# A change to a kernel

A Trainium2 kernel in raw Bass. Each change is traced through the code before it is run; then its result is given, and at the end why.

## The inputs

From the reference program:

~~~python
kernel_name = 'mk_xattn_ffn_d4_seqx_r8_7de162'
~~~

The reference program's inputs, by name, type and shape:

~~~text
x: float32 [16, 64, 256]
ctx_2048: float32 [16, 64, 256]
L0_xattn_w: float32 [256]
L0_xattn_u: float32 [256]
L0_ffn_W_gate: float32 [16, 256]
L0_ffn_W_qkv: float32 [768, 256]
L1_xattn_wq: float32 [256, 256]
L1_xattn_bq: float32 [256]
L1_xattn_wkv: float32 [512, 256]
L1_xattn_bkv: float32 [512]
L1_xattn_wp: float32 [256, 256]
L1_xattn_bp: float32 [256]
L1_ffn_input2: float32 [256, 256]
L1_ffn_scale: float32 []
L1_ffn_scale1: float32 []
L2_ffn_w_gate_up: float32 [2048, 256]
L2_ffn_w_proj: float32 [256, 1024]
L3_ffn_gate_w: float32 [8, 256]
L3_ffn_w1: float32 [8, 896, 256]
L3_ffn_w2: float32 [8, 256, 896]
L3_ffn_w3: float32 [8, 896, 256]
~~~

## The kernel

This version passes the check below. Parts that the changes do not touch are left out, as marked.

~~~python
from contextlib import ExitStack
import concourse.bass as bass
from concourse import mybir
F32 = mybir.dt.float32
BF16 = mybir.dt.bfloat16
I32 = mybir.dt.int32
U32 = mybir.dt.uint32
ALU = mybir.AluOpType
ACT = mybir.ActivationFunctionType
AX = mybir.AxisListType
P = 128
B, T, D = 16, 64, 256
N = B * T
NT = N // P
# ... lines 15 to 22 left out
UNITS = N // DH
# ... lines 24 to 34 left out
SLOTS = (2 * N + E8 * (P - 1)) // P
ROWS8 = 2 * N + SLOTS * P
STAGES = 8
# ... lines 38 to 40 left out
    def link(self, ins):
        self.n = self.n + 1
        ins.then_inc(self.sem, 1)
        self.eng.wait_ge(self.sem, self.n)
def program(nc, x, ctx_2048, ctx_channels, L0_xattn_w, L0_xattn_u, L0_ffn_W_gate, L0_ffn_W_qkv, L1_xattn_wq, L1_xattn_bq,
            L1_xattn_wkv, L1_xattn_bkv, L1_xattn_wp, L1_xattn_bp, L1_ffn_input2, L1_ffn_scale, L1_ffn_scale1,
            L2_ffn_w_gate_up, L2_ffn_w_proj, L3_ffn_gate_w, L3_ffn_experts, out):
    with ExitStack() as ctx:
# ... lines 49 to 58 left out
        X = sb("X", [P, NT * D])
        XN = sb("XN", [P, NT * D])
# ... lines 61 to 90 left out
        def ps(b, lo=0, hi=512):
            return bank[b // 2][:, 512 * (b % 2) + lo:512 * (b % 2) + hi]
        C = carve(NT * D)
        CT = carve(KC, N)
        XT = carve(KC, N)
# ... lines 96 to 114 left out
        x_done = sem("residual_tiles_done")
        s_out = sem("out_stored")
        s_turn, s_turned = sem("turned_in_psum"), sem("turned_ready")
        TURN = {n: 2 * KC * j for j, n in enumerate(("wkv", "att0", "att1", "att1out", "tern", "moe"))}
# ... lines 119 to 124 left out
        DEC, O, G, A, E, A2, E2, EV2, PS_, QS_, EV, DEN, NUM = ([carve(N + 4) for _ in range(KC)] for _ in range(13))
        wqs = carve(4, 4)
        top[0] = after_raw
        QT = carve(KC, N)
# ... lines 129 to 132 left out
        KT = wide[:, 0:KC * N].rearrange("p (a b) -> p a b", a=KC)
        V = wide[:, KC * N:KC * N + NT * D].rearrange("p (a b) -> p a b", a=NT)
        wide_at = [KC * N + NT * D]
# ... lines 136 to 160 left out
        cpart = [carve(N * D // P, dt=BF16, at=N * D // P // 2 * j) for j in range(3)]
        crest = carve(N * D // P // 2, at=N * D // P // 2 * 3)
        qpart = [carve(N * D // P, dt=BF16) for j in range(3)]
        qrest = [carve(D) for _ in range(2)]
        PT5 = [carve(N) for j in range(4)]
        f8a, f8b = carve(N), carve(N)
        q1T = carve(KC, N, dt=BF16)
# ... lines 168 to 172 left out
        q1 = wide[:, 2 * N:3 * N].bitcast(BF16)
# ... lines 174 to 176 left out
        OALL = [wide[:, N * (2 + j):N * (3 + j)].rearrange("p (q d) -> p q d", d=D) for j in range(2)]
        NUM5 = [wide[:, at + D * j:at + D * j + D] for at in (4 * N, 0) for j in range(2)]
        DEN5 = [wide[:, at + 2 * D + D * j:at + 3 * D + D * j] for at in (4 * N, 0) for j in range(2)]
# ... lines 180 to 206 left out
        XT6 = carve(KC, N)
        x6rest = carve(KC, N)
        x6 = [carve(KC, N, dt=BF16) for _ in range(3)]
# ... lines 210 to 222 left out
        XT8 = wide[:, 0:KC * N].rearrange("p (c t) -> p c t", c=KC)
        at8 = [KC * N]
# ... lines 225 to 235 left out
        cnt_b = small(NT * E8 // 2).bitcast(BF16)
        before = small(P // 2).bitcast(BF16)
        onesb = small(P // 2).bitcast(BF16)
# ... lines 239 to 245 left out
        weight8 = sb("weight8", [P, 2, NT])
# ... lines 247 to 253 left out
        YG = region[:, 0:2 * NT * D].rearrange("p (k t d) -> p k t d", k=2, t=NT)
# ... lines 255 to 265 left out
        xn_dram = nc.dram_tensor("norm_rows", (N, D), F32, kind="Internal").ap()
        ys_dram = nc.dram_tensor("choice_results", (ROWS8, D), F32, kind="Internal").ap()
        s_moe = Signals("moe_")
        def tile_stats(e, s, i):
            e.wait_ge(x_done, NT * (s - 1) + i + 1)
            e.bn_stats(stats[:, 6 * i:6 * i + 6], X[:, D * i:D * i + D])
        def vec_norm(e, ch, s, first=0):
            if s and s != 5:
                e.wait_ge(x_done, NT * s)
            for i in range(first, NT):
                if s == 5:
                    e.wait_ge(x_done, NT * (s - 1) + i + 1)
                last = e.bn_stats(stats[:, 6 * i:6 * i + 6], X[:, D * i:D * i + D])
# ... lines 279 to 284 left out
        def norm_tiles(e, s, lo, hi):
            e.wait_ge(s_rstd, NT * s + hi)
            for i in range(lo, hi):
                e.tensor_scalar(XN[:, D * i:D * i + D], X[:, D * i:D * i + D], meanvar[:, 2 * i:2 * i + 1],
                                rstd[:, i:i + 1], ALU.subtract, ALU.mult).then_inc(s_xn, 1)
        def norm_variance(e, ch, s, lo, hi, first=None):
            for i in range(lo if first is None else first, hi):
                last = e.bn_stats(stats[:, 6 * i:6 * i + 6], X[:, D * i:D * i + D])
# ... lines 293 to 300 left out
        def quantise(e, ch, src, dst, sc):
            ch.link(e.tensor_reduce(sc[:, 0:1], src, AX.X, ALU.max, apply_absolute_value=True))
# ... lines 303 to 333 left out
        def pool_attention(e, ch, s):
# ... lines 335 to 354 left out
            else:
# ... lines 356 to 369 left out
                for i in range(NT):
                    xi = X[:, D * i:D * i + D]
                    e.tensor_tensor(xi, xi, bprow, ALU.add).then_inc(s_att["bias_added"], 1)
        def pe_attention(e, s, token_to_channel, turn_half, project_half):
# ... lines 374 to 388 left out
            def key_value(i):
# ... lines 390 to 394 left out
                if i == 0:
                    e.wait_ge(s_turned, TURN["att0"] + KC)
                    e.wait_ge(x_done, NT)
# ... lines 398 to 501 left out
        def act_attention(e, ch, s, leave, turned, leave_half):
# ... lines 503 to 514 left out
            def key_T(i):
# ... lines 516 to 518 left out
                e.activation(kTs, ps(4 + i % 2, 320, 320 + P), ACT.Copy).then_inc(s_att["key_T_ready"], 1)
            def probs(i):
# ... lines 521 to 523 left out
                e.activation(PR[i % 2], SS[i % 2], ACT.Exp, scale=HD ** -0.5).then_inc(s_att["probs_ready"], 1)
            def value_blocks(i):
# ... lines 526 to 535 left out
                for b in range(2):
                    for h2 in range(2):
# ... lines 538 to 543 left out
                        last = e.activation(dst, src, ACT.Copy)
                last.then_inc(s_att["value_blocks"], 1)
            def probs_T(i):
# ... lines 547 to 549 left out
                e.activation(PT[:, 0:512], bank[1][:, 0:512], ACT.Copy).then_inc(s_att["probs_T_scalar"], 1)
# ... lines 551 to 580 left out
        def vec_attention(e, ch, s):
            def quantise_norm(lo, hi):
                norm_tiles(e, 2, lo, hi)
                e.wait_ge(s_xn, 2 * NT + hi)
                amax, scale, inv = (gate[:, j, lo:hi] for j in range(3))
                half = XN[:, D * lo:D * hi]
                ch.link(e.tensor_reduce(amax, half.rearrange("p (t d) -> p t d", d=D), AX.X, ALU.max,
                                        apply_absolute_value=True))
                ch.link(e.tensor_scalar(scale, amax, 1.0 / 127.0, 1e-8, ALU.mult, ALU.max))
                ch.link(e.reciprocal(inv, scale))
                for i in range(lo, hi):
                    xi = XN[:, D * i:D * i + D]
                    last = e.tensor_scalar(xi, xi, inv[:, i - lo:i - lo + 1], 127.0, ALU.mult, ALU.min)
                ch.link(last)
                ch.link(e.tensor_scalar(half, half, -127.0, MAGIC, ALU.max, ALU.add))
                for i in range(lo, hi):
                    xi = XN[:, D * i:D * i + D]
                    e.tensor_scalar(xi, xi, MAGIC, scale[:, i - lo:i - lo + 1], ALU.subtract, ALU.mult)\
                        .then_inc(s_att["norm_quantised"], 1)
            def select(i):
# ... lines 601 to 608 left out
                e.tensor_reduce(nmx[:, 0:1], lg, AX.X, ALU.max, negate=True).then_inc(s_att["gates_read"], 1)
# ... lines 610 to 612 left out
                ch.link(e.tensor_reduce(gate[:, 5, 1:2], gate[:, 1, :], AX.X, ALU.max))
# ... lines 614 to 622 left out
                ch.link(e.tensor_reduce(SEL[:, i, :].rearrange("p (s d) -> p s d", d=HD),
                                        tmp.rearrange("p (s h d) -> p s d h", h=H, d=HD), AX.X, ALU.add))
                e.tensor_scalar(SEL[:, i, HD:2 * HD], SEL[:, i, HD:2 * HD], gate[:, 5, 2:3], None, ALU.mult).then_inc(s_att["kv_selected"], 1)
            def shift(i):
# ... lines 627 to 630 left out
                ch.link(e.tensor_reduce(gate[:, 6, :], src, AX.X, ALU.max))
# ... lines 632 to 640 left out
            def normalise(i):
# ... lines 642 to 645 left out
                if s == 0:
# ... lines 647 to 650 left out
                    xi = X[:, D * i:D * i + D]
                    e.tensor_tensor(xi, xi, dst, ALU.add).then_inc(x_done, 1)
# ... lines 653 to 658 left out
            for t in range(NT + 5):
# ... lines 660 to 671 left out
                if s == 0 and t == NT:
                    e.wait_ge(x_done, NT + 4)
# ... lines 674 to 676 left out
                if s == 0 and t == NT + 3:
                    e.wait_ge(x_done, 2 * NT)
# ... lines 679 to 681 left out
        def vec_middle(e, ch):
# ... lines 683 to 685 left out
            def variance(s, lo, hi):
                e.wait_ge(x_done, NT * (s - 1) + hi)
                norm_variance(e, ch, s, lo, hi, first=hi - 1)
            def add_attention(lo, hi):
                e.wait_ge(s_att["bias_added"], NT)
                for i in range(lo, hi):
                    e.wait_ge(s_att["projected"], i + 2 - i % 2)
                    xi = X[:, D * i:D * i + D]
                    e.tensor_tensor(xi, xi, ps(i // 2, D * (i % 2), D * (i % 2) + D), ALU.add).then_inc(x_done, 1)
                    stats_behind(3, i, lo)
                variance(3, lo, hi)
            def add_f8(lo, hi):
                for i in range(lo, hi):
                    e.wait_ge(s_f8["projected"], i + 2 - i % 2)
                    xi = X[:, D * i:D * i + D]
                    e.scalar_tensor_tensor(xi, ps(i // 2, D * (i % 2), D * (i % 2) + D), fsc[:, 4:5], xi,
                                           ALU.mult, ALU.add).then_inc(x_done, 1)
                    stats_behind(4, i, lo)
                variance(4, lo, hi)
            def round_half(hf):
                cols = slice(N * hf, N * hf + N)
# ... lines 707 to 729 left out
        def pe_f8(e):
            for hf in range(2):
# ... lines 732 to 740 left out
                e.wait_ge(x_done, 2 * NT + 4 * hf + 4)
# ... lines 742 to 746 left out
        def act_f8(e):
            def turned_f8(hf):
                for c in range(KC):
                    g = KC * hf + c
                    e.wait_ge(s_f8["turned_in_psum"], g + 1)
                    e.activation(q1T[:, c, 512 * hf:512 * hf + 512], ps(4 + g).bitcast(BF16)[:, 0:512], ACT.Copy).then_inc(s_f8["turned_ready"], 1)
# ... lines 753 to 757 left out
            e.activation(VT1[:, :, :, DH:2 * DH], ident[:, 0:1].broadcast_to([P, KC * (UNITS + 1) * DH]).rearrange(
                "p (c u k) -> p c u k", c=KC, k=DH), ACT.Copy, bias=1.0, scale=0.0)
            e.activation(VT1[:, :, UNITS, 0:DH], ident[:, 0:KC * DH].rearrange("p (c k) -> p c k", c=KC), ACT.Copy,
                         bias=1.0, scale=0.0).then_inc(s_chan["value_columns"], 1)
            e.wait_ge(s_loaded["ctxT"], 16)
            e.activation(VT1[:, :, 0:UNITS, 0:DH], CT.rearrange("p c (u k) -> p c u k", k=DH), ACT.Copy)\
# ... lines 764 to 833 left out
        def values_in(e, i):
            e.wait_ge(s_chan[f"values_stored{i % 2}"], 16 * (i // 2 + 1))
            if i >= SETS:
                e.wait_ge(x_done, 4 * NT + i - SETS + 1)
# ... lines 838 to 841 left out
        def pool_context_part(e, ch, h_, step):
            half = N * D // P // 2
# ... lines 844 to 862 left out
        def act_blanks(e, stacks, signal):
            for s in stacks:
                rows = s[64:P, :, :].rearrange("p u d -> p (u d)").bitcast(F32)
                last = e.activation(rows, ident[64:P, 0:1].broadcast_to([P - 64, STACK]), ACT.Copy, scale=0.0)
# ... lines 867 to 875 left out
        def score_bank(what, n):
            return ps(SCORE_BANKS[TURNS.index((what, n)) % len(SCORE_BANKS)])
        def turned_maxima(i):
            return score_bank("maxima", i)[0:TU * KC, 0:P]
        def bank_free(e, what, n):
            turn = TURNS.index((what, n)) - len(SCORE_BANKS)
# ... lines 882 to 889 left out
        def pe_channel(e):
            e.wait_ge(x_done, 3 * NT + 4)
# ... lines 892 to 910 left out
            def scores_T(w):
                i = w // TP5
                if w == 0:
                    e.wait_ge(x_done, 4 * NT)
# ... lines 915 to 941 left out
        def act_channel(e):
            def probs(w):
# ... lines 944 to 946 left out
                e.activation(PT5[w % 4], bank[1 + w % 2][:, :], ACT.Exp, scale=QSCALE).then_inc(s_chan["probs_ready"], 1)
            def values(w):
# ... lines 949 to 954 left out
                e.activation(OALL[i % 2][:, q % 4, :], ps(6, 0, D), ACT.Copy).then_inc(s_chan["values_copied"], 1)
# ... lines 956 to 971 left out
        def add_values(e, ch, i):
            e.wait_ge(s_chan["sums_inverted"], i + 1)
            ch.link(e.tensor_tensor(NUM5[i % SETS], NUM5[i % SETS], DEN5[i % SETS], ALU.mult))
            if i == NT - 1:
                e.wait_ge(x_done, 4 * NT + i)
            xi = X[:, D * i:D * i + D]
            e.tensor_tensor(xi, xi, NUM5[i % SETS], ALU.add).then_inc(x_done, 1)
        def vec_channel(e, ch):
            SIGNS = {9 * c + 3: c for c in range(TW // TCH)}
            def maxima(w):
                i = w // TP5
                for u in range(2):
# ... lines 984 to 988 left out
                    e.tensor_reduce(nmax[i % 2][:, at_:at_ + KC], score_bank("scores", n).rearrange("p (c n) -> p c n", c=KC),
                                    AX.X, ALU.max, negate=True).then_inc(s_chan["maxima_ready"], 1)
# ... lines 991 to 1026 left out
        def act_ternary_cast(e, c):
            e.wait_ge(s_tern[f"weights_loaded{c // 2}"], 32)
            e.activation(tern[:, ternary_slices(c)[0]], traw[c], ACT.Copy).then_inc(s_tern["weights_cast"], 1)
        def vec_ternary_sums(e, ch, c):
            cols, g = ternary_slices(c)
            e.wait_ge(s_tern["weights_cast"], c + 1)
            last = e.tensor_reduce(tscale[:, g], by_group(tern[:, cols]), AX.X, ALU.add, apply_absolute_value=True)
# ... lines 1034 to 1062 left out
        def vec_ternary(e, ch):
# ... lines 1064 to 1087 left out
            def add(i):
                e.wait_ge(s_tern["projected"], i + 1)
                e.wait_ge(s_tern["rms_inverted"], i + 1)
                xi = X[:, D * i:D * i + D]
                e.scalar_tensor_tensor(xi, ps(6 + i % 2, 0, D), sinv[:, i:i + 1], xi, ALU.mult, ALU.add).then_inc(x_done, 1)
                if i % 4:
                    tile_stats(e, 6, i - 1)
            def next_norm(t):
                if t == 5:
                    e.wait_ge(x_done, 5 * NT + 4)
# ... lines 1098 to 1123 left out
        def act_ternary(e, ch, turned):
            for g, (dst, _) in enumerate(t6_blocks()):
                e.wait_ge(s_tern["weights_turned"], g + 1)
                e.activation(dst, ps(g % 4 + 4).bitcast(BF16), ACT.Copy).then_inc(s_tern["weights_T_ready"], 1)
# ... lines 1128 to 1139 left out
            def hidden_T(i):
# ... lines 1141 to 1143 left out
                e.activation(HT6[i % 2][:, 0:512], bank[2][:, 0:512], ACT.Copy).then_inc(s_tern["hidden_T_scalar"], 1)
            tile_steps([(gate_silu, 0), (square, 0), (hidden_T, 1)])
        def pe_ternary(e, token_to_channel):
            e.wait_ge(s_chan["probs_ready"], PAIRS)
            e.wait_ge(s_chan["values_copied"], 4 * NT)
            for g, (_, blocks) in enumerate(t6_blocks()):
# ... lines 1150 to 1152 left out
                for j, b in enumerate(blocks):
# ... lines 1154 to 1179 left out
            def project(i):
                e.wait_ge(s_tern["hidden_T_scalar"], i + 1)
                e.wait_ge(s_tern["hidden_T_vector"], i + 1)
                if i >= 2:
                    e.wait_ge(x_done, 5 * NT + i - 1)
# ... lines 1185 to 1189 left out
        def pe_batch(e, turn_half):
# ... lines 1191 to 1201 left out
            def values(i):
                e.wait_ge(s_batch["values_weighed"], i + 1)
                if i >= 2:
                    e.wait_ge(x_done, 6 * NT + i - 1)
# ... lines 1206 to 1215 left out
        def act_batch(e):
            for i in range(NT):
# ... lines 1218 to 1221 left out
                for j in range(4):
                    last = e.activation(PR7[i % 2][:, j, :], bank[i % 2][:, D * j:D * j + D], ACT.Exp,
                                        bias=nmax7[:, i % 2, j:j + 1], scale=D ** -0.5, accum_out=sum7[:, i % 2, j:j + 1])
                last.then_inc(s_batch["probs_ready"], 1)
        def vec_batch(e, ch):
            e.wait_ge(x_done, 6 * NT)
            norm_variance(e, ch, 6, 4, NT, first=NT - 1)
            def maxima(i):
                e.wait_ge(s_batch["scores_made"], i + 1)
                if i >= 2:
                    e.wait_ge(s_batch["probs_ready"], i - 1)
                ch.link(e.tensor_reduce(nmax7[:, i % 2, :], bank[i % 2][:, :].rearrange("p (j d) -> p j d", d=D), AX.X,
                                        ALU.max, negate=True))
                e.tensor_scalar(nmax7[:, i % 2, :], nmax7[:, i % 2, :], D ** -0.5, None, ALU.mult).then_inc(s_batch["maxima_ready"], 1)
            def weigh(i):
                e.wait_ge(s_batch["probs_ready"], i + 1)
                if i >= 2:
                    e.wait_ge(s_batch["values_made"], i - 1)
                ch.link(e.reciprocal(sum7[:, i % 2, :], sum7[:, i % 2, :]))
                for b in range(2):
                    for ec in range(KC):
                        j = 2 * b + ec
                        last = e.tensor_scalar(VT7[i % 2][:, j, :], CT[:, ec, P * i + T * b:P * i + T * b + T],
                                               sum7[:, i % 2, j:j + 1], None, ALU.mult)
                last.then_inc(s_batch["values_weighed"], 1)
            def add(i):
                e.wait_ge(s_batch["values_made"], i + 1)
                xi = X[:, D * i:D * i + D]
                e.tensor_tensor(xi, xi, ps(4 + i % 2, 0, D), ALU.add).then_inc(x_done, 1)
                if i % 4:
                    tile_stats(e, 7, i - 1)
            for t in range(NT + 2):
                if t < NT:
                    maxima(t)
                if t == 0:
                    norm_tiles(e, 6, 4, NT)
                if 0 <= t - 1 < NT:
                    weigh(t - 1)
                if t == 6:
                    norm_tiles(e, 7, 0, 4)
                if 0 <= t - 2 < NT:
                    add(t - 2)
                if t == 5:
                    e.wait_ge(x_done, 6 * NT + 4)
                    norm_variance(e, ch, 7, 0, 4, first=3)
            e.wait_ge(x_done, 7 * NT)
            norm_variance(e, ch, 7, 4, NT, first=NT - 1)
            norm_tiles(e, 7, 4, NT)
        def sp_experts(e):
            e.wait_ge(x_done, 6 * NT)
            e.dma_start(gwT, L3_ffn_gate_w).then_inc(s_moe["router_loaded"], 16)
            for x8 in range(E8):
# ... lines 1274 to 1286 stand in the diff
            last = first + (SLOTS - first) // 2 * 2
            def step(w, par, check):
                for fn, lag in fns:
                    if not check or 0 <= w - lag < SLOTS:
                        fn(w - lag, (par - lag) % 2)
            for w in range(first):
                step(w, w % 2, True)
            with e.Fori(first, last, 2) as w:
                step(w, 0, False)
                step(w + 1, 1, False)
            for w in range(last, SLOTS + most):
                step(w, w % 2, True)
        def pool_experts(e, ch):
            pool_norm(e, 6, 4, NT)
            ch.link(e.memset(before_f, 1.0))
            ch.link(e.affine_select(out=before_f, in_=before_f, compare_op=ALU.is_ge, fill=0.0, base=-1,
                                    pattern=[[1, P]], channel_multiplier=-1))
            ch.link(e.tensor_copy(before, before_f))
            ch.link(e.memset(onesb, 1.0))
            ch.link(e.memset(reset, 1.0))
            ch.link(e.memset(reset[:, :, 0:1], 0.0))
            ch.link(e.memset(rc["ones"], 1.0))
            ch.link(e.iota(rev8, [[-1, E8]], base=E8, channel_multiplier=0, allow_small_or_imprecise_dtypes=True))
            ch.link(e.iota(tile_no, [[1, SLOTS]], base=0, channel_multiplier=0, allow_small_or_imprecise_dtypes=True))
            ch.link(e.iota(lane_no, [[1, P]], base=0, channel_multiplier=0, allow_small_or_imprecise_dtypes=True))
            ch.link(e.iota(slot_no, [[1, SLOTS]], base=0, channel_multiplier=0, allow_small_or_imprecise_dtypes=True))
            ch.link(e.iota(tile_base, [[P, 2 * NT]], base=0, channel_multiplier=0, allow_small_or_imprecise_dtypes=True))
            ch.link(e.iota(lane_1, [[0, 1]], base=1, channel_multiplier=1, allow_small_or_imprecise_dtypes=True))
            ch.link(e.iota(spare_row, [[P, SLOTS]], base=2 * N + 1, channel_multiplier=1, allow_small_or_imprecise_dtypes=True))
            e.sem_inc(s_moe["constants"], 1)
            pool_norm(e, 7, 0, 4)
            pool_norm(e, 7, 4, NT)
            e.wait_ge(s_moe["rows_known"], 1)
            e.wait_ge(s_moe["norm_stored"], 16)
            def load(s):
                if s >= 2:
                    e.wait_ge(s_moe["rows_turned"], s - 1)
                e.indirect_dma_start(xb[s % 2], None, xn_dram,
                                     bass.IndirectOffsetOnAxis(ap=from_row[:, s:s + 1], axis=0)).then_inc(s_moe[f"rows_in{s % 2}"], 16)
            def store(s):
                e.wait_ge(s_moe["results_ready"], s + 1)
                e.indirect_dma_start(ys_dram, bass.IndirectOffsetOnAxis(ap=to_row[:, s:s + 1], axis=0),
                                     yb[s % 2], None).then_inc(s_moe[f"results_stored{s % 2}"], 16)
            for w in range(SLOTS + 4):
                if w < SLOTS:
# ... lines 1332 to 1337 stand in the diff
            def per_tile(a):
                return a.unsqueeze(2).broadcast_to(wide_e)
            def per_expert(a):
                return a.unsqueeze(1).broadcast_to(wide_e)
            e.wait_ge(s_moe["logits_in_psum"], 1)
            e.wait_ge(s_moe["constants"], 1)
            lg = ps(7, 0, NT * E8).rearrange("p (t e) -> p t e", e=E8)
            ch.link(e.tensor_reduce(v["mx"], lg, AX.X, ALU.max))
            e.tensor_tensor(r["lg"], lg, per_tile(v["mx"]), ALU.subtract).then_inc(s_moe["logits_shifted"], 1)
            e.wait_ge(s_moe["logits_exp"], 1)
            ch.link(e.tensor_reduce(v["z"], r["ex"], AX.X, ALU.add))
            ch.link(e.reciprocal(v["rz"], v["z"]))
            ch.link(e.tensor_tensor(r["pr"], r["ex"], per_tile(v["rz"]), ALU.mult))
            for src, m, o in (("pr", "m1", "o1"), ("p2", "m2", "o2")):
                ch.link(e.tensor_reduce(v[m], r[src], AX.X, ALU.max))
                ch.link(e.tensor_tensor(r["m"], r[src], per_tile(v[m]), ALU.is_equal))
                ch.link(e.tensor_tensor(r["key"], r["m"], per_expert(rev8), ALU.mult))
                ch.link(e.tensor_reduce(v["k"], r["key"], AX.X, ALU.max))
                ch.link(e.tensor_tensor(r[o], r["key"], per_tile(v["k"]), ALU.is_equal))
                if o == "o1":
                    ch.link(e.scalar_tensor_tensor(r["p2"], r["o1"], -2.0, r["pr"], ALU.mult, ALU.add))
            e.tensor_tensor(cnt_b.rearrange("p (t e) -> p t e", e=E8), r["o1"], r["o2"], ALU.add).then_inc(s_moe["choices_made"], 1)
            ch.link(e.tensor_tensor(v["den"], v["m1"], v["m2"], ALU.add))
            ch.link(e.reciprocal(v["den"], v["den"]))
            e.tensor_tensor(weight8[:, 0, :], v["m1"], v["den"], ALU.mult)
            ch.link(e.tensor_tensor(weight8[:, 1, :], v["m2"], v["den"], ALU.mult))
            e.wait_ge(s_moe["ranks_made"], 1)
            ch.link(e.tensor_copy(r["tot"], ps(6, 64, 128).rearrange("p (t e) -> p e t", e=E8)))
            ch.link(e.tensor_tensor_scan(r["inc"].rearrange("p a b -> p (a b)"), reset.rearrange("p a b -> p (a b)"),
                                         r["tot"].rearrange("p a b -> p (a b)"), 0.0, ALU.mult, ALU.add))
            ch.link(e.tensor_tensor(r["cnt"], r["inc"], r["tot"], ALU.subtract))
            ch.link(e.tensor_scalar(v["nt"], r["inc"][:, :, NT - 1], 1.0 / P, (P - 1) / (2.0 * P), ALU.mult, ALU.add))
            ch.link(e.tensor_scalar(v["nt"], v["nt"], MAGIC, None, ALU.add))
            ch.link(e.tensor_scalar(v["nt"], v["nt"], MAGIC, None, ALU.subtract))
            ch.link(e.tensor_tensor_scan(v["end"], v["ones"], v["nt"], 0.0, ALU.mult, ALU.add))
            ch.link(e.tensor_tensor(v["base"], v["end"], v["nt"], ALU.subtract))
            ch.link(e.tensor_scalar(v["base"], v["base"], float(P), None, ALU.mult))
            ch.link(e.tensor_tensor(r["pos"], ps(6, 0, 64).rearrange("p (t e) -> p t e", e=E8),
                                    r["cnt"].rearrange("p e t -> p t e"), ALU.add))
            ch.link(e.tensor_tensor(r["pos"], r["pos"], per_expert(v["base"]), ALU.add))
            for k, o in enumerate(("o1", "o2")):
                ch.link(e.tensor_tensor(r["sel"], r["pos"], r[o], ALU.mult))
                ch.link(e.tensor_reduce(posk[:, k, :], r["sel"], AX.X, ALU.add))
            ch.link(e.tensor_scalar(slot_of, posk, 1.0 / P, -(P - 1) / (2.0 * P), ALU.mult, ALU.add))
            ch.link(e.tensor_scalar(slot_of, slot_of, MAGIC, None, ALU.add))
            ch.link(e.tensor_scalar(slot_of, slot_of, MAGIC, None, ALU.subtract))
            ch.link(e.scalar_tensor_tensor(lane_of, slot_of, -float(P), posk, ALU.mult, ALU.add))
            ch.link(e.tensor_tensor(hi_hot[:, :, 0, :], slot_no.unsqueeze(1).broadcast_to([P, 2 * NT, SLOTS]),
                                    slot_of.rearrange("p k t -> p (k t)").unsqueeze(2).broadcast_to([P, 2 * NT, SLOTS]), ALU.is_equal))
            ch.link(e.tensor_tensor(hi_hot[:, :, 1, :], hi_hot[:, :, 0, :],
                                    tile_base.unsqueeze(2).broadcast_to([P, 2 * NT, SLOTS]), ALU.mult))
            ch.link(e.tensor_scalar(hi_hot[:, :, 0, :], hi_hot[:, :, 0, :], lane_1, None, ALU.mult))
            for k in range(2):
                e.tensor_tensor(lo_hot[:, NT * k:NT * k + NT, :], lane_no.unsqueeze(1).broadcast_to([P, NT, P]),
                                lane_of[:, k, :].unsqueeze(2).broadcast_to([P, NT, P]), ALU.is_equal).then_inc(s_moe["rows_marked"], 1)
            e.wait_ge(s_moe["rows_summed"], 1)
            ch.link(e.tensor_copy(spare, ps(3, SLOTS, 2 * SLOTS)))
            ch.link(e.scalar_tensor_tensor(source, ps(3, 0, SLOTS), -1.0, spare, ALU.add, ALU.add))
            ch.link(e.scalar_tensor_tensor(spare, source, 0.0, spare_row, ALU.is_lt, ALU.mult))
            ch.link(e.tensor_tensor(source, source, spare, ALU.add))
            ch.link(e.tensor_copy(to_row[:, :], source))
            e.tensor_scalar(from_row[:, :], to_row[:, :], N - 1, None, ALU.bitwise_and).then_inc(s_moe["rows_known"], 1)
            ch.link(e.tensor_tensor(cmp8, tile_no.unsqueeze(2).broadcast_to([P, SLOTS, E8]),
                                    v["end"].unsqueeze(1).broadcast_to([P, SLOTS, E8]), ALU.is_ge))
            ch.link(e.tensor_reduce(etf, cmp8, AX.X, ALU.add))
            ch.link(e.tensor_scalar(etf, etf, E8 - 1.0, float(ESIZE), ALU.min, ALU.mult))
            e.tensor_copy(etab[:, :], etf).then_inc(s_moe["tile_experts"], 1)
            def hidden(s, par):
                if later(s, 2):
                    e.wait_ge(s_moe["hidden_turned"], s - 1)
                for hf in range(2):
                    cols = slice(I8 // 2 * hf, I8 // 2 * (hf + 1))
                    e.wait_ge(s_moe["silu_ready"], 2 * s + hf + 1)
                    e.tensor_tensor(HB8[par][:, cols], silu8[:, cols], bank[hf][:, 512:512 + I8 // 2], ALU.mult)\
                        .then_inc(s_moe["hidden_ready"], 1)
            def hidden_T(s, par):
                e.wait_ge(s_moe["hidden_turned"], s + 1)
                if later(s, 2):
                    e.wait_ge(s_moe["down_made"], s - 1)
                e.tensor_copy(HT8[par][:, 512:I8], bank[2][:, 512:I8]).then_inc(s_moe["hidden_T_vector"], 1)
            def result(s, par):
                e.wait_ge(s_moe["down_made"], s + 1)
                if later(s, 2):
# ... lines 1421 to 1431 stand in the diff
            e.wait_ge(s_moe["logits_shifted"], 1)
            e.activation(route["ex"], route["lg"], ACT.Exp).then_inc(s_moe["logits_exp"], 1)
            e.wait_ge(s_xn, 8 * NT)
            e.dma_start(xn_dram.rearrange("(t p) d -> p t d", p=P), XN[:, :].rearrange("p (t d) -> p t d", d=D))\
                .then_inc(s_moe["norm_stored"], 16)
            e.wait_ge(s_moe["tile_experts"], 1)
            e.wait_ge(s_moe["rows_known"], 1)
            def rows_T(s, par):
                e.wait_ge(s_moe["rows_turned"], s + 1)
                if later(s, 2):
                    e.wait_ge(s_moe["gate_up_made"], 2 * s - 2)
                e.activation(xbT[par], ps(6, 0, D), ACT.Copy).then_inc(s_moe["rows_T_ready"], 1)
            def gate_silu(s, par):
                for hf in range(2):
                    e.wait_ge(s_moe["gate_up_made"], 2 * s + hf + 1)
                    if later(s, 1):
                        e.wait_ge(s_moe["hidden_ready"], 2 * s + hf - 1)
                    e.activation(silu8[:, I8 // 2 * hf:I8 // 2 * (hf + 1)], bank[hf][:, 0:I8 // 2], ACT.Silu)\
                        .then_inc(s_moe["silu_ready"], 1)
            def hidden_T(s, par):
                e.wait_ge(s_moe["hidden_turned"], s + 1)
                if later(s, 2):
# ... lines 1454 to 1461 stand in the diff
                if hf == 1:
                    e.wait_ge(s_xn, 8 * NT)
                    turn_half(XN, 1, 0)
                e.wait_ge(s_turned, TURN["moe"] + KC * (hf + 1))
                for i in range(4 * hf, 4 * hf + 4):
                    for c in range(KC):
                        last = e.matmul(ps(7, E8 * i, E8 * i + E8), XT8[:, c, P * i:P * i + P], gwT[:, c, :], start=(c == 0),
                                        stop=(c == KC - 1))
            last.then_inc(s_moe["logits_in_psum"], 1)
            e.wait_ge(s_moe["choices_made"], 1)
            e.matmul(ps(6, 0, 64), before, cnt_b, start=True, stop=True)
            e.matmul(ps(6, 64, 128), onesb, cnt_b, start=True, stop=True).then_inc(s_moe["ranks_made"], 1)
            for j in range(2 * NT):
                e.wait_ge(s_moe["rows_marked"], 1 + j // NT)
                last = e.matmul(ps(3, 0, 2 * SLOTS), lo_hot[:, j, :], hi_hot[:, j, :, :].rearrange("p v s -> p (v s)"),
                                start=(j == 0), stop=(j == 2 * NT - 1))
            last.then_inc(s_moe["rows_summed"], 1)
            e.wait_ge(s_moe["tile_experts"], 1)
            e.wait_ge(s_moe["experts_loaded"], 16 * E8)
            def rows_T(s, par):
                e.wait_ge(s_moe[f"rows_in{par}"], 8 * (s - par) + 16)
                if later(s, 1):
                    e.wait_ge(s_moe["rows_T_ready"], s)
                for c in range(KC):
                    last = e.transpose(ps(6, P * c, P * c + P), xb[par][:, P * c:P * c + P], ident[:, :])
                last.then_inc(s_moe["rows_turned"], 1)
            def expert(s):
                return e.value_load(etab[0:1, bass.ds(s, 1)], min_val=0, max_val=(E8 - 1) * ESIZE)
            def gate_up(s, par):
                off = expert(s)
                e.wait_ge(s_moe["rows_T_ready"], s + 1)
                hw = I8 // 2
                for hf in range(2):
                    if later(s, 1):
                        e.wait_ge(s_moe["hidden_ready"], 2 * s + hf - 1)
                    for c in range(KC):
                        for gu in range(2):
                            last = e.matmul(bank[hf][:, 512 * gu:512 * gu + hw], xbT[par][:, P * c:P * c + P],
                                            region[:, bass.ds(off + (2 * gu + c) * I8 + hw * hf, hw)],
                                            start=(c == 0), stop=(c == KC - 1))
                    last.then_inc(s_moe["gate_up_made"], 1)
            def hidden_T(s, par):
                e.wait_ge(s_moe["hidden_ready"], 2 * s + 2)
                if later(s, 1):
                    e.wait_ge(s_moe["hidden_T_scalar"], s)
                    e.wait_ge(s_moe["hidden_T_vector"], s)
                for k in range(I8 // P):
                    last = e.transpose(bank[2][:, P * k:P * k + P], HB8[par][:, P * k:P * k + P], ident[:, :])
                last.then_inc(s_moe["hidden_turned"], 1)
            def down(s, par):
                off = expert(s)
                e.wait_ge(s_moe["hidden_T_scalar"], s + 1)
                e.wait_ge(s_moe["hidden_T_vector"], s + 1)
                if later(s, 1):
                    e.wait_ge(s_moe["results_ready"], s)
                for k in range(I8 // P):
                    last = e.matmul(ps(7, 0, D), HT8[par][:, P * k:P * k + P],
                                    region[:, bass.ds(off + 4 * I8 + D * k, D)], start=(k == 0), stop=(k == I8 // P - 1))
                last.then_inc(s_moe["down_made"], 1)
            slot_steps(e, [(rows_T, 0), (down, 3), (hidden_T, 2), (gate_up, 1)])
        block = ctx.enter_context(nc.Block())
        def tiles_in(e, hf, dst, src, what):
            e.dma_start(dst[:, 4 * D * hf:4 * D * hf + 4 * D].rearrange("p (t d) -> p t d", d=D),
                        src[8 * hf:8 * hf + 8].rearrange("(t b) s d -> (b s) t d", b=2)).then_inc(s_loaded[what], 16)
        def wkv_cols(c, hf, lead=0):
            return slice(512 * hf + lead, 512 * hf + 512 + lead)
        UNITS_WKV = [(c, hf) for hf in range(2) for c in range(KC)]
        @block.sync
        def _(e):
            for hf in range(2):
                tiles_in(e, hf, X[:, :], x, f"x{hf}")
            e.dma_start(wq_raw, L1_xattn_wq.rearrange("(r p) d -> p r d", p=P)).then_inc(s_loaded["wqp"], 16)
            e.dma_start(wp_raw, L1_xattn_wp.rearrange("(r p) d -> p r d", p=P)).then_inc(s_loaded["wqp"], 16)
            e.dma_start(CT, ctx_channels).then_inc(s_loaded["ctxT"], 16)
            for dst, src in ((bqcol, L1_xattn_bq), (bkcol, L1_xattn_bkv[0:D])):
                e.dma_start(dst, src.rearrange("(c p) -> p c", p=P), allow_slow_non_contiguous=True).then_inc(s_loaded["wkv"], 16)
            for dst, src in ((bvrow, L1_xattn_bkv[D:2 * D]), (bprow, L1_xattn_bp)):
                e.dma_start(dst, src.partition_broadcast(P)).then_inc(s_loaded["wkv"], 16)
            e.dma_start(C.rearrange("p (t d) -> p t d", d=D),
                        ctx_2048.rearrange("(t b) s d -> (b s) t d", b=2)).then_inc(s_loaded["ctx"], 16)
            e.dma_start(wqkvT, L0_ffn_W_qkv).then_inc(s_loaded["wqkv"], 16)
            e.dma_start(wgT, L0_ffn_W_gate).then_inc(s_loaded["wqkv"], 16)
            e.dma_start(wkvT, L1_xattn_wkv).then_inc(s_loaded["wkv"], 16)
            e.wait_ge(x_done, NT)
            e.dma_start(q2_raw, L1_ffn_input2.rearrange("(c p) d -> p c d", p=P)).then_inc(s_f8["weights_loaded"], 16)
            e.dma_start(fsc[:, 0:1], L1_ffn_scale.unsqueeze(0).partition_broadcast(P)).then_inc(s_f8["weights_loaded"], 16)
            e.dma_start(fsc[:, 1:2], L1_ffn_scale1.unsqueeze(0).partition_broadcast(P)).then_inc(s_f8["weights_loaded"], 16)
            for c in range(TW // TCH):
                sp_ternary_load(e, c)
            for i in range(NT):
                sp_context_parts(e, i)
# ... lines 1553 to 1563 stand in the diff
        def _(e):
            ch = Chain(e, s_pool)
            e.memset(half_neg[:, :], -0.5)
            ch.link(e.memset(ident[:, :], 0.0))
            ch.link(e.affine_select(out=ident[:, :], in_=ident[:, :], compare_op=ALU.not_equal, fill=1.0, base=0,
                                    pattern=[[-1, P]], channel_multiplier=1))
            e.tensor_copy(identb[:, :], ident[:, :]).then_inc(s_ident, 1)
            ch.link(e.memset(headmask, 1.0))
            ch.link(e.affine_select(out=headmask, in_=headmask, compare_op=ALU.is_ge, fill=0.0, base=0,
                                    pattern=[[-HD, HC]], channel_multiplier=1))
            ch.link(e.affine_select(out=headmask, in_=headmask, compare_op=ALU.is_ge, fill=0.0, base=HD - 1,
                                    pattern=[[HD, HC]], channel_multiplier=-1))
            ch.link(e.iota(revh, [[-1, H]], base=H, channel_multiplier=0, allow_small_or_imprecise_dtypes=True))
            ch.link(e.memset(causal_f, 0.0))
            for b in range(2):
                ch.link(e.affine_select(out=causal_f[T * b:T * b + T, :], in_=causal_f[T * b:T * b + T, :],
                                        compare_op=ALU.is_ge, fill=MASKED, base=0, pattern=[[-1, T]],
                                        channel_multiplier=1))
            ch.link(e.tensor_copy(causal, causal_f.unsqueeze(1).broadcast_to([P, HC, T])))
            for v in VBD:
                ch.link(e.memset(v, 0.0))
            for v in VBD:
                for h2 in range(2):
                    e.memset(v[T * h2:T * h2 + T, :, :, (HD + 1) * h2 + HD:(HD + 1) * h2 + HD + 1], 1.0)\
                        .then_inc(s_att["consts"], 1)
            e.wait_ge(s_att["consts"], 4)
            for hf in range(2):
                pool_norm(e, 0, 4 * hf, 4 * hf + 4)
            e.wait_ge(s_loaded["ctxT"], 16)
            for u, (c, hf) in enumerate(UNITS_WKV):
                cols = wkv_cols(c, hf)
                if u:
                    e.wait_ge(s_den, u)
                e.wait_ge(s_e2, u + 1)
                e.tensor_tensor(EV2[c][:, cols], E2[c][:, cols], CT[:, c, cols], ALU.mult).then_inc(s_ev2, 1)
                e.wait_ge(s_e1, u + 1)
                e.tensor_tensor(EV[c][:, cols], E[c][:, cols], CT[:, c, cols], ALU.mult).then_inc(s_ev, 1)
                if u == 2:
                    pool_norm(e, 1, 0, 4)
            pool_norm(e, 1, 4, NT)
            pool_attention(e, ch, 0)
            pool_attention(e, ch, 1)
            for s in (3, 4):
# ... lines 1607 to 1612 left out
        def _(e):
# ... lines 1614 to 1645 left out
            for g, (_, srcs) in enumerate(blocks):
# ... lines 1647 to 1655 left out
            for u, (c, hf) in enumerate(UNITS_WKV):
# ... lines 1657 to 1671 left out
        def _(e):
# ... lines 1673 to 1682 left out
            def leave_half(dst, hf, first, full, done, bias=None, base=0):
                for c in range(KC):
                    e.wait_ge(full, base + KC * hf + c + 1)
                    d = dst[:, c, 512 * hf:512 * hf + 512]
                    if bias is None:
                        e.activation(d, ps(first + c), ACT.Copy).then_inc(done, 1)
                    else:
                        e.activation(d, ps(first + c), ACT.Identity, bias=bias[:, c:c + 1]).then_inc(done, 1)
            for c in range(KC):
                ch.link(e.activation(DEC[c][:, 0:N], ident[:, 0:1].broadcast_to([P, N]), ACT.Identity, bias=wcol[:, c:c + 1], scale=0.0))
                e.activation(DEC[c][:, 0:N:T], ident[:, 0:N // T], ACT.Copy, bias=NEG, scale=0.0).then_inc(s_dec, 1)
            turned(XT, 4, "wkv")
            for u, (c, hf) in enumerate(UNITS_WKV):
# ... lines 1696 to 1698 left out
                for (p, sp, bp), (q, sq, bq_), done in (((A2[c], 1.0, nwcol), (E2[c], -1.0, wcol), s_e2),
                                                        ((A[c], 1.0, ucol), (E[c], -1.0, nucol), s_e1)):
                    e.activation(p[:, cols], g, ACT.Relu, bias=bp[:, c:c + 1], scale=sp)
                    ch.link(e.activation(q[:, cols], g, ACT.Relu, bias=bq_[:, c:c + 1], scale=sq))
                    e.activation(p[:, cols], p[:, cols], ACT.Exp, scale=-1.0)
                    e.activation(q[:, cols], q[:, cols], ACT.Exp, scale=-1.0).then_inc(done, 1)
            leave(KT, 0, s_att["k_in_psum"], s_att["k_ready"], bkcol)
            for j in range(NT // 2):
                e.wait_ge(s_att["v_in_psum"], 2 * j + 2)
                e.activation(V[:, 2 * j:2 * j + 2, :].rearrange("p t d -> p (t d)"), ps(j), ACT.Copy)\
                    .then_inc(s_att["v_copied"], 2)
            for g, (dst, srcs) in enumerate(w_blocks()):
                e.wait_ge(s_wps, g + 1)
                n = dst.shape[1]
                e.activation(dst, ps(g % 4, 0, n), ACT.Copy).then_inc(s_wt, 1)
# ... lines 1714 to 1721 left out
        def _(e):
# ... lines 1723 to 1742 left out
            for u, (c, hf) in enumerate(UNITS_WKV):
# ... lines 1744 to 1749 left out
            Xv = X[:, :].rearrange("p (t d) -> p t d", d=D)
            def out_tiles(u):
# ... lines 1752 to 1754 left out
                e.tensor_tensor(xs, xs, ps(4 + u).rearrange("p (t d) -> p t d", d=P), ALU.add).then_inc(x_done, 2)
            for u, (c, hf) in enumerate(UNITS_WKV):
# ... lines 1757 to 1772 left out
                if u == 2:
                    out_tiles(0)
                    out_tiles(1)
                    e.wait_ge(x_done, 4)
# ... lines 1777 to 1780 left out
            e.wait_ge(x_done, NT)
# ... lines 1782 to 1797 left out
def kernel(**inputs):
# ... lines 1799 to 1806 left out
    inputs["ctx_channels"] = _channel_rows(_np.asarray(inputs["ctx_2048"]).reshape(N, D))
# ... lines 1808 to 1818 left out
~~~

## The check

Each version is built for the chip and then run in the instruction-level simulator with its race detector on. The run must end, and the outputs must be finite and agree with the reference within bounds. A version can fail by a data race, a semaphore race, a deadlock, NaN or inf, wrong values, a read of memory that it has not written, or a refusal by the build. The simulator fills memory that was never written with NaN and refuses most reads of bytes that still belong to an earlier tile.

## Change 1, to the kernel above

~~~diff
--- before.py
+++ after.py
@@ -1274,13 +1274,14 @@
                 if x8 == E8 - 2:
                     e.wait_ge(x_done, 7 * NT)
                 e.dma_start(region[:, ESIZE * x8:ESIZE * x8 + ESIZE], L3_ffn_experts[x8]).then_inc(s_moe["experts_loaded"], 16)
-        def results_in(e, j):
+        ASIDE8 = (1, 3, 5)
+        BY_VECTOR = [i for i in range(NT) if i not in ASIDE8]
+        LEAVE8 = (0, 2, 1, 4, 6, 3, 7, 5)
+        def results_in(e, i):
             e.wait_ge(s_moe["results_stored0"], 16 * ((SLOTS + 1) // 2))
             e.wait_ge(s_moe["results_stored1"], 16 * (SLOTS // 2))
-            for k in range(2):
-                e.dma_start(YG[:, k, 2 * j:2 * j + 2, :],
-                            ys_dram[N * k + 2 * P * j:N * k + 2 * P * (j + 1), :].rearrange("(t p) d -> p t d", p=P))\
-                    .then_inc(s_moe[f"results_in{j}"], 16)
+            e.dma_start(YG[:, :, i, :], ys_dram[0:2 * N, :].rearrange("(k t p) d -> t p k d", k=2, p=P)[i])\
+                .then_inc(s_moe[f"results_in{i % 2}"], 16)
         def slot_steps(e, fns):
             most = 4
             first = most + 2 + most % 2
@@ -1332,6 +1333,14 @@
                     load(w)
                 if w >= 4:
                     store(w - 4)
+            for n, i in enumerate(ASIDE8):
+                xi = X[:, D * i:D * i + D]
+                for k in range(2):
+                    e.wait_ge(s_moe["results_weighed"], 2 * n + k + 1)
+                    if k == 0:
+                        ch.link(e.tensor_tensor(xi, xi, YG[:, 0, i, :], ALU.add))
+                    else:
+                        e.tensor_tensor(xi, xi, YG[:, 1, i, :], ALU.add).then_inc(s_moe["added_gpsimd"], 1)
         def vec_experts(e, ch):
             r, v = route, rc
             wide_e = [P, NT, E8]
@@ -1421,11 +1430,12 @@
                     e.wait_ge(s_moe[f"results_stored{par}"], 8 * (s - par))
                 e.tensor_copy(yb[par], ps(7, 0, D)).then_inc(s_moe["results_ready"], 1)
             slot_steps(e, [(hidden_T, 2), (result, 3), (hidden, 1)])
-            for i in range(NT):
-                e.wait_ge(s_moe[f"results_in{i // 2}"], 32)
+            for i in BY_VECTOR:
+                e.wait_ge(s_moe[f"results_in{i % 2}"], 16 * (i // 2 + 1))
                 xi = X[:, D * i:D * i + D]
                 ch.link(e.scalar_tensor_tensor(xi, YG[:, 0, i, :], weight8[:, 0, i:i + 1], xi, ALU.mult, ALU.add))
-                e.scalar_tensor_tensor(xi, YG[:, 1, i, :], weight8[:, 1, i:i + 1], xi, ALU.mult, ALU.add).then_inc(x_done, 1)
+                e.scalar_tensor_tensor(xi, YG[:, 1, i, :], weight8[:, 1, i:i + 1], xi, ALU.mult, ALU.add)\
+                    .then_inc(s_moe["added_vector"], 1)
         def act_experts(e, leave_half):
             leave_half(XT8, 0, 6, s_turn, s_turned, base=TURN["moe"])
             leave_half(XT8, 1, 0, s_turn, s_turned, base=TURN["moe"])
@@ -1454,8 +1464,13 @@
                     e.wait_ge(s_moe["down_made"], s - 1)
                 e.activation(HT8[par][:, 0:512], bank[2][:, 0:512], ACT.Copy).then_inc(s_moe["hidden_T_scalar"], 1)
             slot_steps(e, [(rows_T, 0), (hidden_T, 2), (gate_silu, 1)])
-            for j in (1, 3):
-                results_in(e, j)
+            for i in range(1, NT, 2):
+                results_in(e, i)
+            for i in ASIDE8:
+                e.wait_ge(s_moe["results_in1"], 16 * (i // 2 + 1))
+                for k in range(2):
+                    e.activation(YG[:, k, i, :], YG[:, k, i, :], ACT.Copy, scale=weight8[:, k, i:i + 1])\
+                        .then_inc(s_moe["results_weighed"], 1)
         def pe_experts(e, turn_half):
             e.wait_ge(s_moe["router_loaded"], 16)
             for hf in range(2):
@@ -1553,11 +1568,14 @@
             sp_first_keys(e)
             sp_channel(e)
             sp_experts(e)
-            for j in (0, 2):
-                results_in(e, j)
+            for i in range(0, NT, 2):
+                results_in(e, i)
             out_tiles = out.rearrange("(t b) s d -> t (b s) d", b=2)
-            for i in range(NT):
-                e.wait_ge(x_done, NT * (STAGES - 1) + i + 1)
+            for i in LEAVE8:
+                if i in ASIDE8:
+                    e.wait_ge(s_moe["added_gpsimd"], ASIDE8.index(i) + 1)
+                else:
+                    e.wait_ge(s_moe["added_vector"], BY_VECTOR.index(i) + 1)
                 e.dma_start(out_tiles[i], X[:, D * i:D * i + D]).then_inc(s_out, 16)
             e.wait_ge(s_out, 16 * NT)
         @block.gpsimd
~~~

### Trace

1. Hunks in diff order.
   - `results_in` now takes a tile `i`. It issues one DMA into `YG[:, :, i, :]`, adding 16 to `results_in0` or `results_in1`. `ASIDE8`, `BY_VECTOR` and `LEAVE8` are new.
   - `pool_experts` gains a tail of two adds into `X` for tiles 1, 3, 5. It waits on `results_weighed` and increments `added_gpsimd`.
   - `vec_experts` handles `BY_VECTOR` only, with waits on `results_in{i % 2}` and increments of `added_vector`.
   - `act_experts` issues the odd loads, then scales tiles 1, 3, 5 of `YG` in place by `weight8`.
   - Sync issues the even loads and stores the output in `LEAVE8` order, on the two new signals instead of `x_done`.

2. Shapes of the new load. `ys_dram[0:2 * N, :]` has 2048 rows, and `(k t p)` with k=2 and p=128 gives t=8. The view `t p k d` indexed by `[i]` is [128, 2, 256]. `YG[:, :, i, :]` is [128, 2, 256] as well. Row N*k + 128*i + p goes to partition p, the same placement as the old pair of tiles. Partitions are dim 0 on the SBUF side, and both sides are fp32, so no cast is asked of these queues. The operands are legal.

3. Does the load overwrite expert weights still being read? `YG` is a view of `region`. The loader waits `results_stored0` and `results_stored1` at their totals. Each store follows `results_ready`, which follows `down_made`, PE's last read of `region` for that slot. The totals cover all slots, so this closes on the two waits at the head of `results_in`.

4. Lists: `BY_VECTOR` = [0, 2, 4, 6, 7] and `ASIDE8` = (1, 3, 5). `LEAVE8` holds each of 0 to 7 once. Output waits: i=0 gives `added_vector` 1, i=2 gives 2, i=1 gives `added_gpsimd` 1, i=4 gives 3, i=6 gives 4, i=3 gives 2, i=7 gives 5, i=5 gives 3. Each matches the position in which its engine finishes the tile. `s_out` reaches 128 = 16 * NT. No wait is out of reach.

5. GpSimd tail. For n=0 the waits are `results_weighed` 1 and 2, then 3 and 4, then 5 and 6. ScalarE increments once per activation, k=0 then k=1, six in all. The first add is linked, so the second reads a finished `xi`. Operands are fp32 in SBUF and no PSUM is touched. Vector does not write tiles 1, 3, 5 here, and earlier writes to those tiles at stage 7 lie behind `x_done` and the norm chain leading to `results_weighed`. This part is sound.

6. ScalarE tail. `scale=weight8[:, k, i:i + 1]` is a [128, 1] pointer operand, which ACTIVATE accepts. `weight8` is written by Vector before `tile_experts` is signalled, with the k=1 write linked, and ScalarE waits for `tile_experts`. Copy in place over one tile keeps element order. The arithmetic x + w0*y0 + w1*y1 equals the old formula apart from rounding.

7. Do the removed last `x_done` increments leave a waiter behind? Printed waits above 7 * NT existed only in the old output loop, now replaced. The remaining ones go up to `e.wait_ge(x_done, 7 * NT)`. Nothing printed starves.

8. Now the load semaphores. Sync runs `for i in range(0, NT, 2)` with i = 0, 2, 4, 6. For i=0 the two `results_stored` waits pass, then the DMA of tile 0 is issued with +16 on `results_in0`. For i=2 the same waits are already met, so tile 2's DMA is issued at once, also +16 on `results_in0`. Tiles 4 and 6 follow. No wait on `results_in0` stands between them, so four DMAs on one semaphore are in flight together, final value 64. ScalarE does the same with tiles 1, 3, 5, 7 on `results_in1`.

9. What do the consumers wait for? Vector at i=0 waits `results_in0` >= 16, at i=2 >= 32, at i=4 >= 48, at i=6 >= 64, and at i=7 `results_in1` >= 64. ScalarE waits `results_in1` >= 16, 32, 48. Is 16 proof that tile 0 has landed? The Trainium skill's DMA page says a DMA is spread over up to 16 engines that each post +1, that completion is not FIFO per issuing engine, and that two DMAs in flight on one semaphore let a threshold be met by the later one's early increments. With 128 partitions k is 16, so for example 12 increments from tile 0 and 4 from tile 2 reach 16 while four engines of tile 0 are still writing. Vector would then read unfinished bytes of `YG[:, 0, 0, :]`.

10. Does anything else order the loads? Issue on one queue does not order completion across the engines. The old code gave each pair of tiles its own `results_in{j}` and waited for 32, the full sum of its two DMAs, so no partial threshold was used. Only the waits for 64 (tiles 6 and 7) are totals here. Those for 16, 32 and 48 can be met by differing increments.

11. Are the other parity semaphores of the same form? `rows_in{par}` and `results_stored{par}` are safe: `load(s)` waits `rows_turned`, and the copy before `store(s)` waits for the previous store of that parity, so only one DMA per semaphore is in flight. The new pair lacks such a wait.

12. Remaining concern: semaphore names are created by `Signals`, whose lines are left out. By name, four load signals become two and three are added, a net of one. No fault can be read from that.

13. Weighing: geometry, lists, engine legality and the chain of `results_weighed` and `added_*` hold. The certain structural fault is that partial waits on `results_in0` and `results_in1` can be met by increments of several unordered DMAs. This exists on every schedule, since the issues have nothing between them. The read of `YG` before its write lands is its consequence and might be reported as a data race instead, but the ambiguous wait at Vector's i=0 or ScalarE's i=1 comes first. The forecast is a semaphore race.

Verdict before the run: it fails with a semaphore race (chance of passing: 7 in 100).

### Result

The version failed with a semaphore race.

~~~text
SemaphoreRace: DVE (I-7920) waits for semaphore $162 moe_results_in0 >= 16, which can be met by SP (I-299) (incremented it to 16) and also by SP (I-308) (incremented it to 64): on hardware the wait may pass after either.
~~~

## Trying a fix

Steps 8 to 10 found this: the message's DVE I-7920 waits for `moe_results_in0` ($162) >= 16, which SP I-299 or I-308 can meet. A repair must order each load after its predecessor's increments, on `results_in1` too; that needs no new semaphore.

~~~diff
--- before.py
+++ after.py
@@ -1281,4 +1281,6 @@
             e.wait_ge(s_moe["results_stored0"], 16 * ((SLOTS + 1) // 2))
             e.wait_ge(s_moe["results_stored1"], 16 * (SLOTS // 2))
+            if i >= 2:
+                e.wait_ge(s_moe[f"results_in{i % 2}"], 16 * (i // 2))
             e.dma_start(YG[:, :, i, :], ys_dram[0:2 * N, :].rearrange("(k t p) d -> t p k d", k=2, p=P)[i])\
                 .then_inc(s_moe[f"results_in{i % 2}"], 16)
~~~

Sync and ScalarE now issue tile i only after the earlier loads of its parity have completed, so the thresholds 16, 32, 48 and 64 each have one possible set of increments. Each new wait is met by DMAs the same engine already issued, so no cycle can form, and the semaphore count is unchanged. At most two loads are in flight. The remaining risk is a race in the new GpSimd or ScalarE tail that the first message hid; the printed waits order both. Chance of passing: 91 in 100.

The patched version passed the check.

The run confirms that waiting for the same parity's earlier loads before the next issue clears the message on `results_in0`, and nothing was reported on `results_in1`; the patched version was not run on a chip. The patch cures the fault but orders more than needed: it gives up the overlap of loads of one parity. "A repair must order each load" is too strong: the old waits for 32, the full sum per pair, needed no order between the loads.

## Why change 1 failed

The deciding rule is on the Trainium skill's DMA page: a DMA's completion increments come from engines that finish independently, so a partial threshold on a semaphore shared by DMAs in flight does not prove that the first has landed.

A chip could be harmed too: the page reports stale reads on trn2 from this pattern in one test program. This kernel on a chip: not run. The old kernel was protected by `results_in{j}` with a wait for 32, a total.

The trace in hindsight. The forecast was right. Steps 8 and 9 decided it, and step 10 gave the correct contrast with the old wait for 32. Step 12 touched left-out lines and claimed no fault from them. Step 13 left open whether a data race would be reported instead; the message settles that, and it names Vector's wait. The same pattern on `results_in1` is not named by the message; it is likely caught by the same rule, and in the patched version the new wait covers both parities.

To carry over. When a change regroups DMA loads onto fewer semaphores, list every DMA that can be in flight on each one. Then check, for each wait, that it is for the full sum of every load that can have been issued when it passes, or that each load it does not count is issued after that wait or after the increments it counts, since a rising series such as 16, 32, 48 does not by itself identify which transfer has landed.
